# A change to a kernel

A Trainium2 kernel in raw Bass. Each change is traced through the code before it is run; then its result is given, and at the end why.

## The inputs

From the reference program:

~~~python
kernel_name = 'mk_metaformer_d2_conv_nhwc768_r2_f59fe3'
~~~

The reference program's inputs, by name, type and shape:

~~~text
x: float32 [1, 32, 32, 384]
L0_conv_qkv_w: float32 [1152, 384]
L0_conv_qkv_b: float32 [1152]
L0_conv_proj_w: float32 [384, 384]
L0_conv_proj_b: float32 [384]
L0_ffn_gate_w: float32 [8, 384]
L0_ffn_gate_b: float32 [8]
L0_ffn_w_fc: float32 [8, 1536, 384]
L0_ffn_b_fc: float32 [8, 1536]
L0_ffn_w_proj: float32 [8, 384, 1536]
L0_ffn_b_proj: float32 [8, 384]
L1_conv_wq: float32 [384, 384]
L1_conv_bq: float32 [384]
L1_conv_wk: float32 [384, 384]
L1_conv_bk: float32 [384]
L1_conv_wv: float32 [384, 384]
L1_conv_bv: float32 [384]
L1_conv_wo: float32 [384, 384]
L1_conv_bo: float32 [384]
L1_conv_attn_biases: float32 [12, 2]
L1_conv_ln1_g: float32 [384]
L1_conv_ln1_b: float32 [384]
L1_conv_ln3_g: float32 [384]
L1_conv_ln3_b: float32 [384]
L1_conv_w1: float32 [384, 1536]
L1_conv_b1: float32 [1536]
L1_conv_w2: float32 [1536, 384]
L1_conv_b2: float32 [384]
L1_ffn_gate_w: float32 [384, 6]
L1_ffn_gate_b: float32 [6]
L1_ffn_w1: float32 [6, 384, 1536]
L1_ffn_b1: float32 [6, 1536]
L1_ffn_w2: float32 [6, 1536, 384]
L1_ffn_b2: float32 [6, 384]
~~~

## The kernel

This version passes the check below. Parts that the changes do not touch are left out, as marked.

~~~python
from contextlib import ExitStack
from itertools import groupby
import numpy as np
import concourse.bass as bass
from concourse import mybir
F32 = mybir.dt.float32
F32R = mybir.dt.float32r
BF16 = mybir.dt.bfloat16
U32 = mybir.dt.uint32
I32 = mybir.dt.int32
ALU = mybir.AluOpType
ACT = mybir.ActivationFunctionType
AX = mybir.AxisListType
P = 128
T = 1024
C = 384
META = 4
W = C + META
F = 1536
NT = T // P
NC_ = C // P
NF = F // P
H = 12
D = C // H
HPC = P // D
SCALE = float(D) ** -0.5
HALF = 512
NH = T // HALF
S = 32
V = P // S
ROPE = 8
E0, E1 = 8, 6
EM = 8
TOP = 2
WIDE = 384
NB = WIDE // P
RANK_N = ((320, 256, 320, 320, 256, 256, 256, 256), (384, 256, 384, 384, 320, 320))
NARROW = 256
TILES = EM + TOP * T // NARROW
MOST = T // NARROW
ROWS = TILES + MOST + 2
REGION = T + NARROW
SLOTS = EM * REGION + WIDE
HALVES = 2
TH = NT // HALVES
QT = T // NARROW
CLEARS = 4
H_RING = 3
HELD = 4 * C
QUARTER = 256
NQ = T // QUARTER
HEADS = (0, 4, 8, 1, 2, 3, 5, 6, 7, 9, 10, 11)
DONE_AT = (5, 8, 11)
POOL_HEADS = 2
ROW_DMAS = 4 * (HPC - 1) - (POOL_HEADS - 1)
GROUP = 4
NG = NF // GROUP
ROW_MAX = 96
XN_RING = 4
P_RING = 4
PAIR_RING = 2
PART = T // HPC
EVACS = 2 * HPC
PAIRS = H * NT // 2 - 1
LEAD = 13
NEG = 2
def build(nc, a, out):
    with ExitStack() as ctx:
        program(nc, a, out, ctx)
def maxima_order():
    order = []
    for h in range(H):
        for t in range(NT):
            order.append(("tile", h, t))
            if h and t == NEG - 1:
                order.append(("turn", h - 1, 0))
    order.append(("turn", H - 1, 0))
    return order
def maxima_at(u):
    return 1 + (u % NT == 0)
def alone_from():
    done, u = LEAD, 0
    while done < len(maxima_order()):
        done += maxima_at(u)
        u += 1
    return u
ALONE_FROM = alone_from()
def scores_at(u):
    return 0 if u >= ALONE_FROM and (u - ALONE_FROM) % 2 else 4
def program(nc, a, out, ctx):
    def sb(name, shape, dt=F32, where=ctx):
        return where.enter_context(nc.sbuf_tensor(name, shape, dt))
    def sem(name):
        return ctx.enter_context(nc.semaphore(name))
    grouped = [nc.dram_tensor(f"grouped{n}", (SLOTS, W), F32, kind="Internal").ap() for n in range(2)]
    residual = [nc.dram_tensor("residual0", (T + P, C), F32, kind="Internal").ap(), out]
    LN_PE = {0: 0, 1: NT, 3: 2 * NT, 4: 3 * NT, 5: 4 * NT}
    BY_HALVES = (1, 4, 5)
    ROOTS = {k: sum(2 if j in BY_HALVES else 1 for j in range(k)) for k in range(6)}
    XN = {0: 0, 1: NT, 3: 2 * NT, 4: 3 * NT, 5: 4 * NT}
# ... lines 101 to 117 left out
    def h_tile(f, n_own):
        at = f % (HELD // n_own) * n_own
        return held[:, at:at + n_own]
    ident = sb("ident", [P, P])
    bn_raw = sb("bn_raw", [P, NT, 6])
    bn_mv = sb("bn_mv", [P, NT, 2])
# ... lines 124 to 139 left out
    nothing = sb("nothing", [P, NB, META])
# ... lines 141 to 213 left out
    bank = ctx.enter_context(nc.psum_tensor("bank", [P, 8, HALF], F32))
    G = {}
    def named(name):
        if name not in G:
            G[name] = sem(name)
        return G[name]
    EACH = {"qk_mm": NT, "qk": NT, "qk_tr": NT, "hi": NT, "lo": NT, "v_mm": NT, "v": NT,
# ... lines 221 to 224 left out
    def since(n, name, value):
        return named(name), n * EACH[name] + value
# ... lines 227 to 229 left out
    def _(sp):
        def load(name, dst, src):
            sp.dma_start(dst, src).then_inc(named(name), 16)
            loads[name] = loads.get(name, 0) + 16
        def attention_weights(n, pre):
            load(f"{pre}w", w_qkv[:, :, :], a[f"{pre}qkv"].rearrange("(c p) n -> p c n", p=P))
            load(f"{pre}w", b_qkv[:, :], a[f"{pre}bqkv"].partition_broadcast(P))
            load(f"{pre}bias_o", b_o[:, :], a[f"{pre}bo"].partition_broadcast(P))
        def stacks(n, pre):
            for qr in range(NQ):
                sp.wait_ge(*since(n, "lo", 2 * (qr + 1)))
                tok = slice(qr * QUARTER, (qr + 1) * QUARTER)
                for j in range(HPC):
                    done = named(f"{pre}stack{qr % 2}" if j else f"{pre}first{qr % 2}")
# ... lines 244 to 258 left out
        def weights(n, pre, index, w1_src, w2_src):
            if index:
                sp.wait_ge(named(f"{pre}w1_lo"), NG * index)
            sp.dma_start(w1[:, :, :], w1_src.rearrange("(c p) n -> p c n", p=P)).then_inc(named(f"{pre}w1_in"), 16)
            if index:
                sp.wait_ge(named(f"{pre}w2_lo"), NG * index)
            sp.dma_start(w2[:, :, :], w2_src.rearrange("(c p) n -> p c n", p=P)).then_inc(named(f"{pre}w2_in"), 16)
        def later_experts(n, pre, n_e):
            src1 = a[f"{pre}w1"].rearrange("e k n -> (e k) n")
            src2 = a[f"{pre}w2"].rearrange("e k n -> (e k) n")
            sp.wait_ge(named("plan"), n + 1)
            for r in range(1, n_e):
                lane = sp.value_load(plan[0:1, 3, r:r + 1], min_val=0, max_val=n_e - 1)
                weights(n, pre, n + r, src1[bass.ds(lane * C, C), :], src2[bass.ds(lane * F, F), :])
        def put_residual(n, pre):
            for half in range(NH):
                of_half = slice(half * NT // NH, (half + 1) * NT // NH)
                sp.wait_ge(named("b2_add"), NT * n + (half + 1) * NT // NH)
                sp.dma_start(residual[n][half * HALF:half * HALF + HALF, :].rearrange("(t p) c -> p t c", p=P),
                             x_res[:, of_half, :]).then_inc(named(f"{pre}put"), 16)
            sp.dma_start(residual[n][T:T + P, :], x_res[:, 0, :]).then_inc(named(f"{pre}put"), 16)
# ... lines 280 to 317 left out
    TABLES = 8
    CONST = 16 * 5
    FFC = [32, 64, 80]
# ... lines 321 to 323 left out
        def step(ins):
            n[0] += 1
            ins.then_inc(done, 1)
            pool.wait_ge(done, n[0])
# ... lines 328 to 359 left out
    def tables(pool):
# ... lines 361 to 367 left out
        pool.iota(tile_no[:, :], pattern=[[1, ROWS]], base=0, channel_multiplier=0,
                  allow_small_or_imprecise_dtypes=True).then_inc(done, 1)
        pool.memset(rows[:, 0, :], 0.0).then_inc(done, 1)
        pool.wait_ge(done, 6)
        pool.iota(row_token[:, 0:1], pattern=[[0, 1]], base=T, channel_multiplier=1,
                  allow_small_or_imprecise_dtypes=True).then_inc(done, 1)
        rank_tables(pool)
        pool.iota(lanes[:, :], pattern=[[1, EM]], base=0, channel_multiplier=0,
                  allow_small_or_imprecise_dtypes=True).then_inc(done, 1)
        pool.wait_ge(done, TABLES)
    def runs(of):
        start = 0
        for value, group in groupby(of + (of[-1],) * (EM - len(of))):
            n = len(list(group))
            yield value, slice(start, start + n)
            start += n
    def rank_tables(pool):
        done, n = named("ranked"), 0
        for k in range(2):
            pool.iota(ranked[:, k, 0, 1:EM], pattern=[[-1, EM - 1]], base=EM - 2, channel_multiplier=0,
                      allow_small_or_imprecise_dtypes=True).then_inc(done, 1)
            pool.memset(ranked[:, k, 0, 0:1], 2.0e6).then_inc(done, 1)
            n += 2
# ... lines 391 to 398 left out
    def clear(pool):
        part = SLOTS // P // CLEARS
        for to in grouped:
            for i in range(CLEARS):
                pool.dma_start(to[i * part * P:(i + 1) * part * P, :].rearrange("(t p) c -> p t c", p=P),
                               rows[:, 0, :].unsqueeze(1).to_broadcast([P, part, W])).then_inc(named("cleared"), 16)
    def exchange(pool, n, pre, n_e):
# ... lines 406 to 416 left out
        PUT = 16
# ... lines 418 to 470 left out
    def low_by_pool(pool, pre, index):
        for i in range(NG):
            own = slice(F // NG * i, F // NG * (i + 1))
            pool.wait_ge(named(f"{pre}w1_hi"), NG * index + i + 1)
            pool.tensor_tensor(w1_lo[:, :, own], w1[:, :, own], w1_hi[:, :, own].bitcast(F32),
                               ALU.subtract).then_inc(named(f"{pre}w1_lo"), 1)
    def middle_rows(pool, n):
        for t in range(NT):
            pool.wait_ge(*since(n, "hi", t + 1))
            for j in range(POOL_HEADS):
                ins = pool.tensor_copy(k_stack[D:2 * D, j:H:HPC, t * P:(t + 1) * P],
                                       stage[D * j:D * j + D, t // 2 % 2, 2, :,
                                             P * (t % 2):P * (t % 2) + P].bitcast(F32))
                ins.then_inc(named("pool_rows"), 1)
        pool.wait_ge(*since(n, "pool_rows", POOL_HEADS * NT))
    def sum_pairs(pool, n):
        for g in range(PAIRS):
            pool.wait_ge(*since(n, "exp", 2 * g + 2))
            if g >= PAIR_RING:
                pool.wait_ge(*since(n, "den_mm", g - PAIR_RING + 1))
            pool.tensor_tensor(pairs[:, g % PAIR_RING, :], probs[:, 2 * g % P_RING, :],
                               probs[:, (2 * g + 1) % P_RING, :], ALU.add).then_inc(named("pair"), 1)
    @block.gpsimd
    def _(pool):
        pool.memset(ident[:, :], 0.0).then_inc(named("id0"), 1)
        pool.wait_ge(named("id0"), 1)
        pool.affine_select(out=ident[:, :], in_=ident[:, :], compare_op=ALU.not_equal, fill=1.0, base=0,
                           pattern=[[-1, P]], channel_multiplier=1).then_inc(named("ident"), 1)
        pool.wait_ge(named("ident"), 1)
        tables(pool)
        for n, pre in enumerate(("l0", "l1")):
            if n:
                pool.wait_ge(named("all_out"), 1)
            pool.memset(k_stack[ROW_MAX:ROW_MAX + 1, :, :].bitcast(F32), 1.0).then_inc(named("ones"), 1)
            pool.wait_ge(named("ones"), 2 * n + 1)
            pool.memset(ones_v[:, :], 1.0).then_inc(named("ones"), 1)
            if n:
                variate_tables(pool)
                pool.wait_ge(named("bias_of"), H)
            pool.wait_ge(named("ones"), 2 * n + 2)
            middle_rows(pool, n)
            acc = flat if n else x_res
            pool.wait_ge(named(f"{pre}bias_o"), 16)
            pool.wait_ge(named("xn"), NT * (3 if n else 1))
            for t in range(NT):
                pool.tensor_tensor(acc[:, t, :], acc[:, t, :], b_o[:, :], ALU.add).then_inc(named("bo"), 1)
            if not n:
                clear(pool)
            sum_pairs(pool, n)
            pool.wait_ge(*since(n, "att", NC_ * NT))
            low_by_pool(pool, pre, 0)
            if n:
                for t in range(NT):
                    tok = slice(t * P, (t + 1) * P)
                    pool.wait_ge(named("xT"), LN_PE[4] + t + 1)
                    pool.tensor_copy(rows_hi[:, t, 0:C].rearrange("p (c q) -> p c q", c=NC_),
                                     xT[:, :, tok]).then_inc(named("xT_hi"), 1)
                low_by_pool(pool, pre, 1)
            else:
                pool.wait_ge(named("cleared"), 16 * 2 * CLEARS)
                pool.iota(row_token, pattern=[[P, NT]], base=0, channel_multiplier=1,
                          allow_small_or_imprecise_dtypes=True).then_inc(named("row_token"), 1)
                pool.wait_ge(*since(n, "proj_add", NT))
                pool.memset(nothing[:, :, :], 0.0).then_inc(named("h_zero"), 1)
                pool.memset(h_hi[:, :, NARROW:WIDE].bitcast(F32), 0.0).then_inc(named("h_zero"), 1)
                pool.memset(h_lo[:, :, NARROW:WIDE].bitcast(F32), 0.0).then_inc(named("h_zero"), 1)
                pool.wait_ge(named("row_token"), 1)
                pool.wait_ge(named("h_zero"), 3)
            exchange(pool, n, pre, E1 if n else E0)
    @block.vector
    def _(dve):
        chain = [0]
        def step(ins):
            chain[0] += 1
            ins.then_inc(named("dve_chain"), 1)
            dve.wait_ge(named("dve_chain"), chain[0])
        def stats(src, t):
            step(dve.bn_stats(bn_raw[:, t, :], src[:, t, :]))
            dve.bn_aggr(bn_mv[:, t, :], bn_raw[:, t, :]).then_inc(named("stats"), 1)
        def root(k, variance, eps, half=None):
            of = slice(0, NT) if half is None else slice(half * NT // 2, (half + 1) * NT // 2)
            dve.tensor_scalar(var_eps[:, of], variance[:, of], eps, None, ALU.add).then_inc(named("var"), 1)
            dve.wait_ge(named("std"), ROOTS[k] + (half or 0) + 1)
            step(dve.reciprocal(rstd0[:, of], std[:, of]))
            step(dve.tensor_tensor(newton[:, of], rstd0[:, of], rstd0[:, of], ALU.mult))
            step(dve.tensor_tensor(newton[:, of], newton[:, of], var_eps[:, of], ALU.mult))
            step(dve.tensor_scalar(newton[:, of], newton[:, of], -0.5, 1.5, ALU.mult, ALU.add))
            step(dve.tensor_tensor(rstd[:, of], newton[:, of], rstd0[:, of], ALU.mult))
# ... lines 559 to 574 left out
        def normalize(k, src, eps, dst=None, half=None):
            tiles_of = range(NT) if half is None else range(half * NT // 2, (half + 1) * NT // 2)
            dve.wait_ge(named("stats"), XN[k] + tiles_of.stop)
            root(k, bn_mv[:, :, 1], eps, half)
            for t in tiles_of:
                if k == 1 and t == 0:
                    dve.wait_ge(named("cleared"), 16 * 2 * CLEARS)
                if dst is None and t >= XN_RING:
                    dve.wait_ge(named("ln_tr"), LN_PE[k] + t - XN_RING + 1)
                to = dst[:, t, :] if dst is not None else xn[:, t % XN_RING, :]
                dve.tensor_scalar(to, src[:, t, :], bn_mv[:, t, 0:1], rstd[:, t:t + 1],
                                  ALU.subtract, ALU.mult).then_inc(named("xn"), 1)
        def qkv(n, pre):
# ... lines 588 to 590 left out
            for t in range(NT + 1):
# ... lines 592 to 603 left out
                if t:
                    u = t - 1
                    dve.wait_ge(*since(n, "hi", u + 1))
                    if u % 2 == 0 and u >= 4:
                        dve.wait_ge(named(f"{pre}first{u // 2 % 2}"), 16 * 3 * (u // 4))
                        dve.wait_ge(named(f"{pre}stack{u // 2 % 2}"), 16 * ROW_DMAS * (u // 4))
                    for i in range(2):
                        tok = slice(P * (u % 2), P * (u % 2) + P)
                        ins = dve.tensor_tensor(stage[:, u // 2 % 2, 2 * i + 1, :, tok],
                                                bank[:, 6 + i, 0:C].rearrange("p (c q) -> p c q", c=NC_),
# ... lines 614 to 634 left out
        def attention(n, pre):
            order = maxima_order()
            at = [0]
            def maxima(count):
                for _ in range(count):
                    if at[0] == len(order):
                        return
                    kind, h, t = order[at[0]]
                    dve.wait_ge(*since(n, "mx_mm", at[0] + 1))
                    pair = 2 * (at[0] % 2)
                    if kind == "tile":
                        ins = dve.tensor_reduce(row_max[:, h, t:t + 1], bank[:, pair:pair + 2, :], AX.XY, ALU.max)
# ... lines 647 to 651 left out
                    else:
                        if h >= 2:
                            dve.wait_ge(named(f"{pre}shifted{h % 2}"), 16 * (h // 2))
                        dve.tensor_copy(shift[:, h % 2, :], bank[0:NT, pair, 0:P]).then_inc(named("shift"), 1)
                    at[0] += 1
            def divide(c, t):
                tok = slice(t * P, (t + 1) * P)
                step(dve.reciprocal(den[:, c, tok], den[:, c, tok]))
                dve.tensor_tensor(attT[:, c, tok], attT[:, c, tok], den[:, c, tok],
                                  ALU.mult).then_inc(named("att"), 1)
            maxima(LEAD)
            divided = 0
            for u in range(H * NT):
                maxima(maxima_at(u))
                c, t = divmod(divided, NT)
                if c < NC_ - 1 and u >= NT * (DONE_AT[c] + 1) + 8 + 2 * t:
                    dve.wait_ge(*since(n, "acc_copy", EVACS * (DONE_AT[c] + 1)))
                    divide(c, t)
# ... lines 670 to 687 left out
        def gating(k, n_e, half):
            of = slice(TH * half, TH * half + TH)
            if half == 0:
                dve.wait_ge(named("const"), CONST)
# ... lines 692 to 713 left out
        def slots(k, n_e, half):
            of = slice(TH * half, TH * half + TH)
            wide = [P, TH, EM]
            dve.tensor_copy(row_lane[:, of], top_f[:, of, 0])
# ... lines 718 to 788 left out
        def high_weights(pre, index):
            dve.wait_ge(named(f"{pre}w1_in"), 16 * index + 16)
            for i in range(NG):
                own = slice(F // NG * i, F // NG * (i + 1))
                dve.tensor_copy(w1_hi[:, :, own], w1[:, :, own]).then_inc(named(f"{pre}w1_hi"), 1)
                low_weights(pre, index, False, i)
        def low_weights(pre, index, second, only=None):
            for i in range(NG) if only is None else (only,):
                if second:
                    own = slice(GROUP * i, GROUP * i + GROUP)
                    dve.wait_ge(named(f"{pre}w2_hi"), NG * index + i + 1)
                    dve.tensor_tensor(w2_lo[:, own, :], w2[:, own, :], w2_hi[:, own, :].bitcast(F32),
                                      ALU.subtract).then_inc(named(f"{pre}w2_lo"), 1)
                else:
                    own = slice(F // NG * i, F // NG * (i + 1))
                    dve.wait_ge(named(f"{pre}w1_hi"), NG * index + i + 1)
                    dve.tensor_tensor(w1_lo[:, :, own], w1[:, :, own], w1_hi[:, :, own].bitcast(F32),
                                      ALU.subtract).then_inc(named(f"{pre}w1_lo"), 1)
        def experts(k, pre, n_e):
            def rows_low(g):
                for b in range(NB):
                    own = slice(b * P, b * P + P)
                    dve.wait_ge(named(f"{pre}x_hi"), NB * g + (b + 1))
                    dve.tensor_tensor(xt_lo[:, :, own], bank[:, 3 + b, 0:C].rearrange("p (c q) -> p c q", c=NC_),
                                      xt_hi[:, :, own].bitcast(F32), ALU.subtract).then_inc(named(f"{pre}x_lo"), 1)
            rows_low(0)
            low_weights(pre, k, True)
            dve.wait_ge(named("plan"), k + 1)
            for r in range(n_e):
                n_tiles = dve.value_load(plan[0:1, 0, r:r + 1], min_val=1, max_val=MOST)
                first = dve.value_load(plan[0:1, 1, r:r + 1], min_val=0, max_val=TILES)
                first_block = dve.value_load(plan[0:1, 2, r:r + 1], min_val=0, max_val=TILES * NB)
                with dve.Fori(0, n_tiles) as i:
                    rows_low(first + i + 1)
                if r + 1 < n_e:
                    high_weights(pre, k + r + 1)
                    for i in range(NG):
                        if i < NG - 1:
                            dve.wait_ge(named(f"{pre}w2_free{i}"), first + n_tiles)
                        else:
                            dve.wait_ge(named(f"{pre}y_mm"), first_block + n_tiles * -(-RANK_N[k][r] // P))
                        if i == 0:
                            dve.wait_ge(named(f"{pre}w2_in"), 16 * (k + r + 1) + 16)
                        own = slice(GROUP * i, GROUP * i + GROUP)
                        dve.tensor_copy(w2_hi[:, own, :], w2[:, own, :]).then_inc(named(f"{pre}w2_hi"), 1)
                        low_weights(pre, k + r + 1, True, i)
        def take_back():
            for t in range(NT):
                dve.wait_ge(named(f"x_back{t // 2}"), 16)
                stats(x_res, t)
        def mlp(normalize_half):
            for t in range(NT):
                tok = slice(t * P, (t + 1) * P)
                dve.wait_ge(named("xT_hi"), t + 1)
                dve.tensor_tensor(xT_lo[:, :, tok], xT[:, :, tok],
                                  rows_hi[:, t, 0:C].rearrange("p (c q) -> p c q", c=NC_).bitcast(F32),
                                  ALU.subtract).then_inc(named("xT_low"), 1)
            low_weights("l1", 0, True)
            for q in range(QT):
                for f in range(NF):
                    at = NF * q + f
                    dve.wait_ge(named("hT_hi"), at + 1)
                    dve.tensor_tensor(h_lo[:, f, 0:NARROW], h_tile(f, NARROW),
                                      h_hi[:, f, 0:NARROW].bitcast(F32), ALU.subtract).then_inc(named("hT_low"), 1)
# ... lines 853 to 856 left out
        def add_outputs(q):
            for t in range(NT // QT * q, NT // QT * (q + 1)):
                dve.wait_ge(named("ff_y"), t + 1)
                dve.tensor_tensor(x_res[:, t, :], x_res[:, t, :], bank[:, 6 + t % 2, 0:C],
                                  ALU.add).then_inc(named("ff_add"), 1)
                dve.wait_ge(named("ff_add"), t + 1)
                stats(x_res, t)
        def route(k, pre, n_e):
            for half in range(HALVES):
                gating(k, n_e, half)
                slots(k, n_e, half)
            planning(k, n_e)
            output_bias(k)
            experts(k, pre, n_e)
# ... lines 871 to 886 left out
    def _(act):
        preloads = [0]
        def root(k, half=None):
            of = slice(0, NT) if half is None else slice(half * NT // 2, (half + 1) * NT // 2)
            act.wait_ge(named("var"), ROOTS[k] + (half or 0) + 1)
            act.activation(std[:, of], var_eps[:, of], ACT.Sqrt).then_inc(named("std"), 1)
        def to_xT(k, aff=None, between=None, then=None):
            if aff is not None:
                act.wait_ge(named("const"), CONST)
            if k in BY_HALVES:
                root(k, 0)
            if between is not None:
                between()
            for t in range(NT):
                if k in BY_HALVES and t == 2:
                    root(k, 1)
                    if then is not None:
                        preload(then)
                act.wait_ge(named("ln_tr"), LN_PE[k] + t + 1)
                tok = slice(t * P, (t + 1) * P)
                if aff is None:
                    ins = act.activation(xT[:, :, tok], bank[:, t % 4, 0:C].rearrange("p (c q) -> p c q", c=NC_),
# ... lines 909 to 914 left out
        def high_halves(n, pre):
            for t in range(NT):
                act.wait_ge(*since(n, "qk_tr", t + 1))
                if t % 2 == 0 and t >= 4:
                    act.wait_ge(named(f"{pre}first{t // 2 % 2}"), 16 * 3 * (t // 4))
                    act.wait_ge(named(f"{pre}stack{t // 2 % 2}"), 16 * ROW_DMAS * (t // 4))
# ... lines 921 to 934 left out
        def softmax(n, pre):
            def keep(h, i):
                part, sums = divmod(i, 2)
                c, j = divmod(HEADS[h], HPC)
                to = den if sums else attT
                act.activation(to[D * j:D * j + D, c, part * PART:part * PART + PART],
                               bank[D * part:D * part + D, 6 + h % 2, sums * PART:sums * PART + PART],
                               ACT.Copy).then_inc(named("acc_copy"), 1)
            act.wait_ge(*since(n, "v_mm", NT))
            for u in range(H * NT):
# ... lines 945 to 950 left out
                act.activation(probs[:, u % P_RING, :], bank[:, b:b + 2, :].rearrange("p a b -> p (a b)"), ACT.Exp,
                               scale=SCALE).then_inc(named("exp"), 1)
                if h and 3 <= kt < 7:
                    act.wait_ge(*since(n, "pv", NT * h))
                    act.wait_ge(*since(n, "den_mm", NT // 2 * h))
# ... lines 956 to 961 left out
        def preload(func):
            act.activation(idle[:, :], ident[0:1, 0:1], func).then_inc(named("preload"), 1)
            preloads[0] += 1
            act.wait_ge(named("preload"), preloads[0])
        def high_weights(pre, index, second):
            for i in range(NG):
                if i == 0:
                    act.wait_ge(named(f"{pre}w2_in" if second else f"{pre}w1_in"), 16 * index + 16)
                if second:
                    own = slice(GROUP * i, GROUP * i + GROUP)
                    act.activation(w2_hi[:, own, :], w2[:, own, :], ACT.Copy).then_inc(named(f"{pre}w2_hi"), 1)
                else:
                    own = slice(F // NG * i, F // NG * (i + 1))
                    act.activation(w1_hi[:, :, own], w1[:, :, own], ACT.Copy).then_inc(named(f"{pre}w1_hi"), 1)
        def mlp_gelu():
            act.wait_ge(named("ffc"), FFC[1])
            for q in range(QT):
                for f in range(NF):
                    at = NF * q + f
                    act.wait_ge(named("ff_h"), at + 1)
                    if at >= HELD // NARROW:
                        act.wait_ge(named("hT_low"), at - HELD // NARROW + 1)
                    act.activation(h_tile(f, NARROW), bank[:, f % H_RING, 0:NARROW], ACT.Gelu,
                                   bias=b1[:, E0 + E1, f:f + 1]).then_inc(named("ff_g"), 1)
                    act.wait_ge(named("ff_g"), at + 1)
                    act.activation(h_hi[:, f, 0:NARROW], h_tile(f, NARROW),
                                   ACT.Copy).then_inc(named("hT_hi"), 1)
        def experts(k, pre, n_e, func, row):
            def rows_high(g):
                for b in range(NB):
                    own = slice(b * P, b * P + P)
                    act.wait_ge(named(f"{pre}x_tr"), NB * g + (b + 1))
                    act.activation(xt_hi[:, :, own], bank[:, 3 + b, 0:C].rearrange("p (c q) -> p c q", c=NC_),
                                   ACT.Copy).then_inc(named(f"{pre}x_hi"), 1)
            def gelus(g, n_own, lane):
                for f in range(NF):
                    act.wait_ge(named(f"{pre}h"), g * NF + (f + 1))
                    if f >= HELD // n_own:
                        act.wait_ge(named(f"{pre}h_lo"), g * NF + (f - HELD // n_own + 1))
                    act.activation(h_tile(f, n_own), bank[:, f % H_RING, 0:n_own], func,
                                   bias=b1[:, bass.ds(lane + row, 1), f]).then_inc(named(f"{pre}g"), 1)
                    act.wait_ge(named(f"{pre}g"), g * NF + (f + 1))
                    act.activation(h_hi[:, f, 0:n_own], h_tile(f, n_own),
                                   ACT.Copy).then_inc(named(f"{pre}h_hi"), 1)
            preload(func)
            rows_high(0)
            act.wait_ge(named("plan"), k + 1)
            for r in range(n_e):
                n_own = RANK_N[k][r]
                blocks = -(-n_own // P)
                n_tiles = act.value_load(plan[0:1, 0, r:r + 1], min_val=1, max_val=MOST)
                first = act.value_load(plan[0:1, 1, r:r + 1], min_val=0, max_val=TILES)
                first_block = act.value_load(plan[0:1, 2, r:r + 1], min_val=0, max_val=TILES * NB)
                lane = act.value_load(plan[0:1, 3, r:r + 1], min_val=0, max_val=n_e - 1)
                with act.Fori(0, n_tiles) as i:
                    g = first + i
                    gb = first_block + i * blocks
                    gelus(g, n_own, lane)
                    rows_high(g + 1)
                    act.wait_ge(named(f"{pre}whose"), 5 * g + 5)
                    act.wait_ge(named(f"{pre}y_out"), gb * 16 + 16)
                    for b in range(blocks):
                        own = min(P, n_own - b * P)
                        act.wait_ge(named(f"{pre}y_mm"), gb + (b + 1))
                        act.activation(y_tile[0:own, b, :], bank[0:own, 6 + b % 2, 0:C], ACT.Copy,
                                       scale=gate[0:own, b:b + 1]).then_inc(named(f"{pre}y_sb"), 1)
        def gap(k):
            for half in range(HALVES):
                of = slice(TH * half, TH * half + TH)
                act.wait_ge(named("gap"), HALVES * k + half + 1)
                act.activation(gates[:, 1, of], gates[:, 0, of], ACT.Exp).then_inc(named("gap_exp"), 1)
        root(0)
        to_xT(0)
        high_halves(0, "l0")
        softmax(0, "l0")
        high_weights("l0", 0, False)
        to_xT(1, then=ACT.Exp)
        gap(0)
        high_weights("l0", 0, True)
        experts(0, "l0", E0, ACT.Gelu_apprx_tanh, 0)
        root(2)
        root(3)
        to_xT(3, 0)
        high_halves(1, "l1")
        softmax(1, "l1")
        high_weights("l1", 0, False)
        to_xT(4, 1, then=ACT.Gelu)
        high_weights("l1", 0, True)
        mlp_gelu()
        to_xT(5, between=lambda: high_weights("l1", 1, False), then=ACT.Exp)
        gap(1)
        high_weights("l1", 1, True)
        experts(1, "l1", E1, ACT.Gelu, E0)
    @block.tensor
    def _(pe):
        def transposes(k, after=None):
            pe.wait_ge(named("ident"), 1)
            for t in range(NT):
                if t < 4 and after is not None:
                    after(t)
                turn(k, t)
            pe.wait_ge(named("xT"), LN_PE[k] + NT)
        def turn(k, t):
            pe.wait_ge(named("xn"), XN[k] + t + 1)
            if t >= 4:
                pe.wait_ge(named("xT"), LN_PE[k] + t - 3)
            tile = flat[:, t, :] if k in (1, 5) else xn[:, t % XN_RING, :]
            for c in range(NC_):
                ins = pe.transpose(bank[:, t % 4, c * P:(c + 1) * P], tile[:, c * P:(c + 1) * P], ident[:, :])
            ins.then_inc(named("ln_tr"), 1)
        def gate_scores(n, k, n_e, t):
            pe.wait_ge(named("xT"), LN_PE[k] + t + 1)
            if t == 0:
                pe.wait_ge(named("const"), CONST)
            at = t % TH * EM
            for c in range(NC_):
                ins = pe.matmul(bank[:, 4 + t // TH, at:at + n_e], xT[:, c, t * P:(t + 1) * P], w_gate[:, n, c, 0:n_e],
                                start=(c == 0), stop=(c == NC_ - 1))
            ins.then_inc(named("gate_mm"), 1)
        def positions(n, half):
            pe.wait_ge(named("routed"), HALVES * n + half + 1)
            to = bank[:, 6 + half, 0:TH * EM].rearrange("p (t e) -> p t e", t=TH)
            for i in range(TH):
                t = TH * half + i
                ins = pe.matmul(to[:, i, :], tri[:, :], routed[:, t, :], start=True, stop=(t == 0))
                for was in range(t):
                    ins = pe.matmul(to[:, i, :], ones_b[:, :], routed[:, was, :], start=False, stop=(was == t - 1))
            if half == HALVES - 1:
                for t in range(NT):
                    ins = pe.matmul(bank[:, 7, TH * EM:TH * EM + EM], ones_b[:, :], routed[:, t, :],
                                    start=(t == 0), stop=(t == NT - 1))
            ins.then_inc(named("counted"), 1)
        def gates_by_halves(n, k, n_e, after):
            for t in range(NT):
                if t < 4:
                    after(t)
                turn(k, t)
                if t:
                    gate_scores(n, k, n_e, t - 1)
                if t == NT - 2:
                    positions(n, 0)
            gate_scores(n, k, n_e, NT - 1)
            positions(n, 1)
        def qkv(n, pre):
            pe.wait_ge(named(f"{pre}w"), 32)
            def product(t, i):
                for c in range(NC_):
                    ins = pe.matmul(bank[:, 3 * (t % 2) + i, 0:C], xT[:, c, t * P:(t + 1) * P],
                                    w_qkv[:, c, C * i:C * i + C], start=(c == 0), stop=(c == NC_ - 1))
                return ins
            for t in range(NT + 1):
                if t < NT:
                    if t >= 2:
                        pe.wait_ge(*since(n, "v", t - 1))
                    product(t, 0)
                    product(t, 1).then_inc(named("qk_mm"), 1)
                if t:
                    u = t - 1
                    pe.wait_ge(*since(n, "qk", u + 1))
                    if u:
                        pe.wait_ge(*since(n, "lo", u))
                    for i in range(2):
                        for c in range(NC_):
                            ins = pe.transpose(bank[:, 6 + i, c * P:(c + 1) * P],
                                               qk_tok[:, C * i + c * P:C * i + c * P + P], ident[:, :])
                    ins.then_inc(named("qk_tr"), 1)
                if t < NT:
                    product(t, 2).then_inc(named("v_mm"), 1)
            pe.wait_ge(*since(n, "lo", NT))
            pe.wait_ge(*since(n, "v", NT))
        def attention(n, pre):
            order = maxima_order()
            at = [0]
            for i in range(2):
                pe.wait_ge(named(f"{pre}first{i}"), 16 * 3 * NQ // 2)
            for by in ("act_rows", "pool_rows"):
                pe.wait_ge(*since(n, by, 2 * NT - 1))
            pe.wait_ge(named("ones"), 2 * (n + 1))
            if n:
                pe.wait_ge(named("bias_of"), H)
            def maxima(count):
                for _ in range(count):
                    if at[0] == len(order):
                        return
                    kind, h, t = order[at[0]]
                    if at[0] >= 2:
                        was, h2, t2 = order[at[0] - 2]
                        if was == "tile":
                            pe.wait_ge(*since(n, "mx_read", NT * h2 + t2 + 1))
                        else:
                            pe.wait_ge(*since(n, "shift", h2 + 1))
                    pair = 2 * (at[0] % 2)
                    tok = slice(t * P, (t + 1) * P)
                    head = HEADS[h]
                    if kind == "tile":
                        if h == NC_ and t == 0:
                            for i in range(2):
                                pe.wait_ge(named(f"{pre}stack{i}"), 16 * ROW_DMAS * NQ // 2)
# ... lines 1160 to 1162 left out
                        for half in range(NH):
                            diag = n and half == own
                            ins = pe.matmul(bank[:, pair + half, :], q_stack[0:ROW_MAX, head, tok],
                                            k_stack[0:ROW_MAX, head, half * HALF:half * HALF + HALF],
                                            start=True, stop=not diag)
                            if diag:
                                o = t * P - own * HALF
                                ins = pe.matmul(bank[:, pair + half, o:o + P], bias_of[:, head, :], key_of[:, :],
                                                start=False, stop=True)
                    else:
                        pe.wait_ge(*since(n, "neg", h + 1))
                        ins = pe.transpose(bank[0:NT, pair, 0:P], neg_max[:, h, :], ident[:, :])
                    ins.then_inc(named("mx_mm"), 1)
                    at[0] += 1
            def values(u):
                h, kt = divmod(u, NT)
                pe.wait_ge(*since(n, "exp", u + 1))
                if kt == 0 and h >= 2:
                    pe.wait_ge(*since(n, "acc_copy", EVACS * (h - 1)))
                head = HEADS[h]
                for j in range(HPC):
                    ins = pe.matmul(bank[D * j:D * j + D, 6 + h % 2, 0:PART], v_tok[:, kt, D * head:D * head + D],
                                    probs[:, u % P_RING, PART * j:PART * j + PART],
                                    start=(kt == 0), stop=(kt == NT - 1), skip_group_check=True)
                if u >= 2 * PAIRS:
                    for j in range(HPC):
                        ins = pe.matmul(bank[D * j:D * j + D, 6 + h % 2, PART:2 * PART], ones_v[:, :],
                                        probs[:, u % P_RING, PART * j:PART * j + PART],
                                        start=False, stop=(kt == NT - 1), skip_group_check=True)
                ins.then_inc(named("pv"), 1)
            def denominators(g):
                h, i = divmod(g, NT // 2)
                pe.wait_ge(*since(n, "pair", g + 1))
                for j in range(HPC):
                    ins = pe.matmul(bank[D * j:D * j + D, 6 + h % 2, PART:2 * PART], ones_v[:, :],
                                    pairs[:, g % PAIR_RING, PART * j:PART * j + PART],
                                    start=False, stop=(i == NT // 2 - 1), skip_group_check=True)
                ins.then_inc(named("den_mm"), 1)
            maxima(LEAD)
            def transposed_scores(u):
# ... lines 1203 to 1206 left out
                if u == ALONE_FROM:
                    pe.wait_ge(*since(n, "mx_read", H * NT))
                    pe.wait_ge(*since(n, "shift", H))
                b = scores_at(u)
                if u and scores_at(u - 1) == b:
                    pe.wait_ge(*since(n, "exp", u))
                elif u:
                    pe.wait_ge(*since(n, "exp", u - 1))
                own = kt // (HALF // P)
                for half in range(NH):
                    diag = n and half == own
                    ins = pe.matmul(bank[:, b + half, :], k_stack[0:ROW_MAX + 1, head, kt * P:(kt + 1) * P],
                                    q_stack[0:ROW_MAX + 1, head, half * HALF:half * HALF + HALF],
                                    start=True, stop=not diag)
                    if diag:
                        o = kt * P - own * HALF
                        ins = pe.matmul(bank[:, b + half, o:o + P], key_of[:, :], bias_of[:, head, :],
                                        start=False, stop=True)
                ins.then_inc(named("st"), 1)
            for u in range(0, H * NT, 2):
                transposed_scores(u)
                maxima(maxima_at(u) + maxima_at(u + 1))
                transposed_scores(u + 1)
                if u:
                    values(u - 2)
                    values(u - 1)
                if u >= 4:
                    denominators(u // 2 - 2)
            values(H * NT - 2)
            denominators(PAIRS - 1)
            values(H * NT - 1)
        def project(n, pre):
            pe.wait_ge(named("w_o"), 16 * (n + 1))
            pe.wait_ge(*since(n, "exp", H * NT))
            for t in range(NT):
                pe.wait_ge(*since(n, "att", NT * (NC_ - 1) + t + 1))
                if t >= 4:
                    pe.wait_ge(*since(n, "proj_add", t - 3))
                for c in range(NC_):
                    ins = pe.matmul(bank[:, t % 4, 0:C], attT[:, c, t * P:(t + 1) * P], w_o[:, c, :],
                                    start=(c == 0), stop=(c == NC_ - 1))
                ins.then_inc(named("proj"), 1)
        def output_bias(k, n_e, ffc):
            pe.wait_ge(named("comb"), k + 1)
            pe.wait_ge(named("ffc"), ffc)
            for t in range(NT):
                if t >= 2:
                    pe.wait_ge(named("combT"), NT * k + t - 1)
                pe.transpose(bank[0:EM, 4 + t % 2, 0:P], comb[:, t, :], ident[:, :]).then_inc(named("comb_tr"), 1)
            for t in range(NT):
                pe.wait_ge(named("combT"), NT * k + t + 1)
                if t >= 2:
                    pe.wait_ge(named("b2_add"), NT * k + t - 1)
                pe.matmul(bank[:, 6 + t % 2, 0:C], combT[0:n_e, t * P:(t + 1) * P], b2[0:n_e, :],
                          start=True, stop=True).then_inc(named("b2_mm"), 1)
            pe.wait_ge(named("b2_add"), NT * (k + 1))
        def experts(k, pre, n_e):
            def rows_turned(g):
                pe.wait_ge(named(f"{pre}x_in"), g * 16 + 16)
                for b in range(NB):
                    for c in range(NC_):
                        ins = pe.transpose(bank[:, 3 + b, c * P:(c + 1) * P], x_tile[:, b, c * P:(c + 1) * P],
                                           ident[:, :])
                    ins.then_inc(named(f"{pre}x_tr"), 1)
            rows_turned(0)
            pe.wait_ge(named("plan"), k + 1)
            for r in range(n_e):
                n_own = RANK_N[k][r]
                blocks = -(-n_own // P)
                n_tiles = pe.value_load(plan[0:1, 0, r:r + 1], min_val=1, max_val=MOST)
                first = pe.value_load(plan[0:1, 1, r:r + 1], min_val=0, max_val=TILES)
                first_block = pe.value_load(plan[0:1, 2, r:r + 1], min_val=0, max_val=TILES * NB)
                with pe.Fori(0, n_tiles) as i:
                    g = first + i
                    gb = first_block + i * blocks
                    pe.wait_ge(named(f"{pre}x_lo"), NB * g + NB)
                    for f in range(NF):
                        if f % (NF // NG) == 0:
                            pe.wait_ge(named(f"{pre}w1_lo"), NG * (k + r) + f // (NF // NG) + 1)
                        if f >= H_RING:
                            pe.wait_ge(named(f"{pre}g"), g * NF + (f - H_RING + 1))
                        n_mm = 0
                        for w_part, x_part in ((w1_lo, xt_hi), (w1_hi, xt_lo), (w1_hi, xt_hi)):
                            for c in range(NC_):
                                ins = pe.matmul(bank[:, f % H_RING, 0:n_own], w_part[:, c, f * P:(f + 1) * P],
                                                x_part[:, c, 0:n_own], start=(n_mm == 0), stop=(n_mm == 3 * NC_ - 1))
                                n_mm += 1
                        ins.then_inc(named(f"{pre}h"), 1)
                    rows_turned(g + 1)
                    for b in range(blocks):
                        if b >= 2:
                            pe.wait_ge(named(f"{pre}y_sb"), gb + (b - 1))
                        for f in range(NF):
                            if b == 0:
                                if f % GROUP == 0:
                                    pe.wait_ge(named(f"{pre}w2_lo"), NG * (k + r) + f // GROUP + 1)
                                pe.wait_ge(named(f"{pre}h_lo"), g * NF + (f + 1))
                            for h_part, w_part in ((h_lo, w2_hi), (h_hi, w2_lo), (h_hi, w2_hi)):
                                ins = pe.matmul(bank[:, 6 + b % 2, 0:C], h_part[:, f, b * P:b * P + P], w_part[:, f, :],
                                                start=(f == 0 and h_part is h_lo),
                                                stop=(f == NF - 1 and w_part is w2_hi and h_part is h_hi))
                            if b == blocks - 1 and f % GROUP == GROUP - 1 and f < NF - 1:
                                ins.then_inc(named(f"{pre}w2_free{f // GROUP}"), 1)
                        ins.then_inc(named(f"{pre}y_mm"), 1)
        def mlp():
            def hidden(q):
                pe.wait_ge(named("xT_low"), NT // QT * (q + 1))
                tok = slice(q * NARROW, (q + 1) * NARROW)
                for f in range(NF):
                    pe.wait_ge(named("l1w1_lo"), f // (NF // NG) + 1)
                    if q or f >= H_RING:
                        pe.wait_ge(named("ff_g"), NF * q + f - H_RING + 1)
                    n_mm = 0
                    for w_part, low in ((w1_lo, False), (w1_hi, True), (w1_hi, False)):
                        for c in range(NC_):
                            x_part = xT_lo[:, c, tok] if low else rows_hi[:, 2 * q:2 * q + 2, c * P:(c + 1) * P]
                            ins = pe.matmul(bank[:, f % H_RING, 0:NARROW], w_part[:, c, f * P:(f + 1) * P], x_part,
                                            start=(n_mm == 0), stop=(n_mm == 3 * NC_ - 1))
                            n_mm += 1
                    ins.then_inc(named("ff_h"), 1)
            def outputs(q):
                for i in range(NT // QT):
                    t = NT // QT * q + i
                    if t >= 2:
                        pe.wait_ge(named("ff_add"), t - 1)
                    pe.matmul(bank[:, 6 + t % 2, 0:C], ones[0:1, :], b2[0:1, :], start=True, stop=False)
                    for f in range(NF):
                        if i == 0:
                            pe.wait_ge(named("hT_low"), NF * q + f + 1)
                            pe.wait_ge(named("l1w2_lo"), f // GROUP + 1)
                        for last, (h_part, w_part) in enumerate(((h_lo, w2_hi), (h_hi, w2_lo), (h_hi, w2_hi))):
                            ins = pe.matmul(bank[:, 6 + t % 2, 0:C], h_part[:, f, i * P:(i + 1) * P],
                                            w_part[:, f, :], start=False, stop=(f == NF - 1 and last == 2))
                    ins.then_inc(named("ff_y"), 1)
            pe.wait_ge(named("ffc"), FFC[1])
            for q in range(QT):
                hidden(q)
                outputs(q)
        transposes(0)
        qkv(0, "l0")
        attention(0, "l0")
        project(0, "l0")
        gates_by_halves(0, 1, E0, lambda t: pe.wait_ge(*since(0, "proj_add", t + 5)))
        output_bias(0, E0, FFC[0])
        experts(0, "l0", E0)
        transposes(3)
        qkv(1, "l1")
        attention(1, "l1")
        project(1, "l1")
        transposes(4, lambda t: pe.wait_ge(*since(1, "proj_add", t + 5)))
        mlp()
        gates_by_halves(1, 5, E1, lambda t: pe.wait_ge(named("ff_g"), QT * NF))
        output_bias(1, E1, FFC[2])
        experts(1, "l1", E1)
def kernel(**inputs):
    import concourse.bacc as bacc
    from concourse.bass_utils import run_bass_kernel_spmd
    i = {k: np.asarray(v) for k, v in inputs.items()}
    def turned(w):
        return np.ascontiguousarray(np.swapaxes(w, -1, -2))
    def by_channel(v, n):
        return np.ascontiguousarray(np.moveaxis(v.reshape(v.shape[:-1] + (n, P)), -1, 0))
    pair = np.arange(ROPE, dtype=np.float32)
    angles = np.arange(T, dtype=np.float32)[:, None] / (np.float32(10000.0) ** (np.float32(2.0) * pair / np.float32(D)))
    trig = np.stack([np.cos(angles), np.sin(angles)]).astype(np.float32).reshape(2, NT, P, ROPE).transpose(2, 0, 1, 3)
    arrays = {
        "x": i["x"].reshape(T, C),
        "trig": trig,
        "affine": np.stack([by_channel(np.stack([i["L1_conv_ln1_g"], i["L1_conv_ln1_b"]]), NC_),
                            by_channel(np.stack([i["L1_conv_ln3_g"], i["L1_conv_ln3_b"]]), NC_)], axis=1),
        "l0qkv": turned(i["L0_conv_qkv_w"]), "l0bqkv": i["L0_conv_qkv_b"],
        "l0wo": turned(i["L0_conv_proj_w"]), "l0bo": i["L0_conv_proj_b"],
        "l0gate_w": turned(i["L0_ffn_gate_w"]), "l0gate_b": i["L0_ffn_gate_b"],
        "l0w1": turned(i["L0_ffn_w_fc"]), "l0w2": turned(i["L0_ffn_w_proj"]), "l0b2": i["L0_ffn_b_proj"],
        "b1": by_channel(np.concatenate([i["L0_ffn_b_fc"], i["L1_ffn_b1"], i["L1_conv_b1"][None]]), NF),
        "l1qkv": np.concatenate([i["L1_conv_wq"], i["L1_conv_wk"], i["L1_conv_wv"]], axis=1),
        "l1bqkv": np.concatenate([i["L1_conv_bq"], i["L1_conv_bk"], i["L1_conv_bv"]]),
        "l1wo": i["L1_conv_wo"], "l1bo": i["L1_conv_bo"],
        "attn_biases": turned(i["L1_conv_attn_biases"]),
        "mlp_w1": i["L1_conv_w1"], "mlp_w2": i["L1_conv_w2"], "mlp_b2": i["L1_conv_b2"][None],
        "l1gate_w": i["L1_ffn_gate_w"], "l1gate_b": i["L1_ffn_gate_b"],
        "l1w1": i["L1_ffn_w1"], "l1w2": i["L1_ffn_w2"], "l1b2": i["L1_ffn_b2"],
    }
    nc = bacc.Bacc("TRN2", target_bir_lowering=False, num_devices=1)
    arrays = {f"in_{k}": np.ascontiguousarray(v) for k, v in arrays.items()}
    aps = {k[3:]: nc.dram_tensor(k, v.shape, mybir.dt.from_np(v.dtype), kind="ExternalInput").ap()
           for k, v in arrays.items()}
    out = nc.dram_tensor("out_x", (T + P, C), F32, kind="ExternalOutput").ap()
    build(nc, aps, out)
    r = run_bass_kernel_spmd(nc, [arrays], core_ids=[0])
    return r.results[0]["out_x"][:T].reshape(1, 32, 32, C)
~~~

## The check

Each version is built for the chip and then run in the instruction-level simulator with its race detector on. The run must end, and the outputs must be finite and agree with the reference within bounds. A version can fail by a data race, a semaphore race, a deadlock, NaN or inf, wrong values, a read of memory that it has not written, or a refusal by the build. The simulator fills memory that was never written with NaN and refuses most reads of bytes that still belong to an earlier tile.

## Change 1, to the kernel above

~~~diff
--- before.py
+++ after.py
@@ -1052,13 +1052,22 @@
         gap(1)
         high_weights("l1", 1, True)
         experts(1, "l1", E1, ACT.Gelu, E0)
+    SPARE = slice(C, C + P)
+    BUSY_AT_LN = {0: 36, 3: 80, 4: 0}
+    BUSY_HALF, BUSY_BIAS, BUSY_EXPERTS = 8, 3, 12
     @block.tensor
     def _(pe):
+        def busy(count):
+            for _ in range(count):
+                pe.matmul(bank[:, 7, SPARE], ident[:, :], ident[:, :], start=True, stop=True)
         def transposes(k, after=None):
             pe.wait_ge(named("ident"), 1)
+            busy(BUSY_AT_LN[k])
             for t in range(NT):
                 if t < 4 and after is not None:
                     after(t)
+                if t == 4 and k in BY_HALVES:
+                    busy(BUSY_HALF)
                 turn(k, t)
             pe.wait_ge(named("xT"), LN_PE[k] + NT)
         def turn(k, t):
@@ -1095,6 +1104,8 @@
             for t in range(NT):
                 if t < 4:
                     after(t)
+                if t == 4:
+                    busy(BUSY_HALF)
                 turn(k, t)
                 if t:
                     gate_scores(n, k, n_e, t - 1)
@@ -1259,7 +1270,9 @@
                     pe.wait_ge(named("b2_add"), NT * k + t - 1)
                 pe.matmul(bank[:, 6 + t % 2, 0:C], combT[0:n_e, t * P:(t + 1) * P], b2[0:n_e, :],
                           start=True, stop=True).then_inc(named("b2_mm"), 1)
+                busy(BUSY_BIAS)
             pe.wait_ge(named("b2_add"), NT * (k + 1))
+            busy(BUSY_EXPERTS)
         def experts(k, pre, n_e):
             def rows_turned(g):
                 pe.wait_ge(named(f"{pre}x_in"), g * 16 + 16)
@@ -1339,6 +1352,7 @@
                                             w_part[:, f, :], start=False, stop=(f == NF - 1 and last == 2))
                     ins.then_inc(named("ff_y"), 1)
             pe.wait_ge(named("ffc"), FFC[1])
+            busy(BUSY_HALF)
             for q in range(QT):
                 hidden(q)
                 outputs(q)
~~~

### Trace

1. The hunks, in order.
- Constants: `SPARE = slice(C, C + P)` is columns 384:512. `BUSY_AT_LN = {0: 36, 3: 80, 4: 0}`, `BUSY_HALF, BUSY_BIAS, BUSY_EXPERTS = 8, 3, 12`.
- `busy(count)`: TensorE matmuls `ident` by `ident` into `bank[:, 7, SPARE]`, `start=True, stop=True`, with no wait and no increment.
- `transposes`: `busy(BUSY_AT_LN[k])` after the `ident` wait, and `busy(8)` at t = 4 when k is in `BY_HALVES`.
- `gates_by_halves`: `busy(8)` at t = 4.
- `output_bias`: `busy(3)` after each `b2_mm` matmul, and `busy(12)` after the last `b2_add` wait.
- `mlp`: `busy(8)` after the `ffc` wait.

2. Is the operand legal? The output is [128, 128] fp32 in columns 384:512 of a 512-column bank, so it fits in one bank. `ident` is fp32 in SBUF, [128, 128], used as both operands. `transposes` is called with k = 0, 3 and 4, and all three are keys of `BUSY_AT_LN`. `ident` is written by Pool, and `pe.wait_ge(named("ident"), 1)` precedes the first `busy`. No new memory is allocated.

3. The rule that matters. The Trainium skill, page "PSUM — Partial Sum Buffer", states that two engines touching the same bank and quadrant at once collide even on disjoint columns. It also states that a start matmul clears the written-bits of the whole bank on the quadrants written. Each `busy` writes all 128 partitions of bank 7. Each call site therefore raises two questions. Is another engine reading bank 7? Is an accumulation open in bank 7?

4. `transposes(0)`, `busy(36)`. This is the start of the kernel and nothing has used bank 7. The first foreign read in printed lines is the Vector read of `bank[:, 6 + i, 0:C]` in `qkv`. It waits on `hi`, which follows `qk_tr`, incremented by a TensorE instruction issued after the 36 matmuls. The Trainium skill, page "TensorE: Matmul & The Clock Gate", states that matmuls finish in program order. The read is ordered after the writes.

5. `gates_by_halves(0, 1, ...)`, `busy(8)` at t = 4. The last earlier readers of bank 7 are the `keep` copies of odd heads (`6 + h % 2`, h = 11). `project` waits `since(n, "att", NT * (NC_ - 1) + t + 1)`, values 17 to 24. The divides of the last chunk need `den` and `attT` from those copies. Their wait is in left-out lines of the Vector `attention`. The unchanged `positions(n, 1)` writes bank 7 later under the same chain, so this site adds no earlier point than the `att` wait. `positions(n, 0)` at t = 6 writes bank 6, and `positions(n, 1)` writes bank 7 after `busy` with its own start flags. No group is open in bank 7 at t = 4.

6. `output_bias(0, ...)`, second loop. Each trip runs:
`pe.wait_ge(named("combT"), NT * k + t + 1)`;
for t >= 2, `pe.wait_ge(named("b2_add"), NT * k + t - 1)`;
the matmul into `bank[:, 6 + t % 2, 0:C]`, which increments `b2_mm`;
and now `busy(3)` into bank 7.
The Vector `output_bias` is left out. The printed waits still fix its role. Bank `6 + t % 2` is rewritten only after `b2_add` reaches t − 1, so the instruction counted as `b2_add` number t + 1 is the one that frees the bank of tile t. It must read that PSUM result, and only VectorE or ScalarE can do that.

7. The trips by hand, k = 0.
- t = 0: matmul into bank 6, `b2_mm` = 1. `busy(3)` writes bank 7. Earlier readers of bank 7 include the position readers in `slots`, and they precede `comb` on the Vector queue. The reader of tile 0 uses bank 6. There is no clash here.
- t = 1: matmul into bank 7, columns 0:384, `b2_mm` = 2. The increment releases the reader of tile 1, which reads bank 7. TensorE goes straight on to three matmuls into bank 7, columns 384:512, with no wait. Nothing orders them against that read.
- t = 2: waits `b2_add` >= 1, which covers tile 0 only. It writes bank 6, then `busy(3)` writes bank 7. The read of tile 1 (`b2_add` = 2) has still not been awaited.
- t = 3: waits `b2_add` >= 2, writes bank 7, and `busy(3)` again runs beside the reader of tile 3.
- t = 7: waits `b2_add` >= 6, writes bank 7, and `busy(3)` overlaps the read of tile 7. The wait for `b2_add` >= 8 comes only after it.

Does the disjoint column range save it? By step 3 it does not, because both accesses span all four quadrants of bank 7. The bytes of the result are not overwritten, and the cleared written-bits do no harm because each `b2_mm` matmul has `start=True`. The fault is the unordered TensorE write and foreign read in one bank, on trips 1 to 7.

8. `busy(12)` follows `pe.wait_ge(named("b2_add"), NT * (k + 1))`, so all eight reads are done. The next group in bank 7 is the `y` product for b = 1, opened with `start=(f == 0 and h_part is h_lo)`. This site is clean.

9. `transposes(3)`, `busy(80)`. It follows `experts(0, "l0", E0)` with only the `ident` wait, which was met long ago. The last rank r = 7 has `n_own` = 256 and `blocks` = 2. Block b = 1 goes to bank 7 and increments `l0y_mm`. ScalarE then runs `act.activation(y_tile[0:own, b, :], bank[0:own, 6 + b % 2, 0:C], ...)` with own = 128. TensorE waits on `y_sb` only for b >= 2, so it never waits for that copy. The 80 matmuls write bank 7 while ScalarE reads it. This is a second conflict, and both sides are in printed lines.

10. The remaining sites.
- `transposes(4)`: `busy(0)` emits nothing. `busy(8)` at t = 4 comes after the `att` and `proj_add` waits, when bank 7 has no reader.
- `mlp`, `busy(8)`: it precedes every `ff_y`, and `outputs` opens its group with the `ones`/`b2` start matmul. No accumulation is broken.
- `gates_by_halves(1, 5, ...)`: `busy(8)` follows `turn(5, 3)`, which waits `xn` >= 36. That value follows the statistics of tiles 0 to 3. Whether the `ff_add` read of tile 7 in bank 7 is complete by then depends on the order in left-out lines of the Vector `mlp`.
- `output_bias(1, ...)` repeats step 7.

11. Weighing. No semaphore count changes and `busy` never waits, so no deadlock or semaphore race arises. Values stay intact, since `SPARE` is outside 0:C and no open group loses its bits. Two unordered same-bank pairs remain on every schedule. The first met is in `output_bias(0)` at t = 1, and the second is `busy(80)` against the last ScalarE `y_tile` copy. The Trainium skill does not say whether the race detector tracks PSUM by bank or by byte. A byte-level check would let this version through. The forecast is a data race reported as a PSUM bank conflict on bank 7.

Verdict before the run: it fails with a data race (chance of passing: 17 in 100).

### Result

The version failed with a data race.

~~~text
PsumBankConflict: PSUM bank conflict (core 0): DVE READ(bank) and the earlier PE WRITE(bank) both use PSUM bank 7, partitions 0-31, and nothing orders them: the earlier instruction is PE instruction #1300 and engine DVE is only synchronized with PE instructions through #1293.
Prior Instruction I-13479 :  PE Matmult out=[dt.float32@bank_set+3968:[[4096, 128], [1, 128]]] in=[dt.float32@ident_set:[[128, 128], [1, 128]], dt.float32@ident_set:[[128, 128], [1, 128]]] start_tensor_calc=True stop_tensor_calc=True tile_size=(128, 128) tile_position=(0, 0) 
Current Instruction I-4358 : DVE TensorTensor wait:S[b2_mm]>=2 out=[dt.float32@x_res_set+384:[[3072, 128], [1, 384]]] in=[dt.float32@x_res_set+384:[[3072, 128], [1, 384]], dt.float32@bank_set+3584:[[4096, 128], [1, 384]]] op=AluOpType.add  update:S[b2_add]++1
~~~

## Trying a fix

Steps 6 and 7 found it: `busy(3)` in `output_bias` is PE #1300, DVE's `b2_mm` >= 2 read of bank 7 covers PE only through #1293. Steps 9 and 10 name two sibling sites. Fillers need quiet banks: 0 generally, 5 at t = 4, when ScalarE may read 0.

~~~diff
--- before.py
+++ after.py
@@ -1058,7 +1058,7 @@
     @block.tensor
     def _(pe):
-        def busy(count):
+        def busy(count, quiet=0):
             for _ in range(count):
-                pe.matmul(bank[:, 7, SPARE], ident[:, :], ident[:, :], start=True, stop=True)
+                pe.matmul(bank[:, quiet, SPARE], ident[:, :], ident[:, :], start=True, stop=True)
         def transposes(k, after=None):
             pe.wait_ge(named("ident"), 1)
@@ -1068,5 +1068,5 @@
                     after(t)
                 if t == 4 and k in BY_HALVES:
-                    busy(BUSY_HALF)
+                    busy(BUSY_HALF, 5)
                 turn(k, t)
             pe.wait_ge(named("xT"), LN_PE[k] + NT)
@@ -1106,5 +1106,5 @@
                     after(t)
                 if t == 4:
-                    busy(BUSY_HALF)
+                    busy(BUSY_HALF, 5)
                 turn(k, t)
                 if t:
~~~

In `output_bias` and `mlp`, the full `xT` waits have freed bank 0; after `experts`, the `h_lo` waits likely cover its last GELU read. At t = 4, the `exp` wait in `project` has freed bank 5, whose gate group is still closed. All later readers wait on later TensorE increments. No count or allocation changes. The remaining risk is a left-out reader of bank 0 or 5, judged small because unchanged matmuls soon reuse both. Chance of passing: 90 in 100.

The patched version passed the check.

The pass confirms that the reported pair is gone; the patched version was not run on a chip. It is a cure: the fillers move to banks whose readers are already awaited, with no added wait and every filler kept. The hunks were tested together, so neither the `busy(80)` clash nor the need for bank 5 is proven alone. The forecast's reason for bank 5, that ScalarE may read bank 0 at t = 4, holds only in `transposes(4)`: in `gates_by_halves`, `gate_scores` at t = 3 has already waited for the `xT` copy of tile 2, which follows the copy of tile 0 out of bank 0. The `h_lo` argument rests on left-out lines, as the forecast's "likely" admits.

## Why change 1 failed

The deciding rule is the one that step 3 cites: two engines must not use one bank and quadrant unordered, even on disjoint columns. Before the change, TensorE next wrote bank 7 at t = 3, after `b2_add` >= 2. After `experts`, ScalarE's `xT` copies, which follow its last `y_tile` copy, came first. A chip would be harmed: an overlap raises `PSUM_COLLISION`, and colliding reads mostly return wrong data.

The trace in hindsight. Step 7 decided it, naming the bank 7 fillers at t = 1 and t = 2 against the read of tile 1. One false statement: step 11, "Values stay intact"; the stored bytes survive, but on a chip the colliding read mostly returns wrong data. The message confirms step 6's inference of the left-out reader (the DVE add into `x_res`) and settles step 11's doubt: the detector tracks bank and quadrant. Steps 4 ("first foreign read"), 5, 7 (t = 0) and 10 rested on left-out lines. The patched version moves the t = 4 fillers to bank 5, so step 10's doubt about bank 7 in `gates_by_halves` no longer matters there.

To carry over. When filler matmuls are added to keep TensorE busy, check at each call site which other engine may still be reading or writing the target PSUM bank in the same quadrants, and which wait covers that access; unused columns of a bank in use give no protection.
